# A change to a kernel

A Trainium2 kernel in raw Bass. Each change is traced through the code before it is run; then its result is given, and at the end why.

## The inputs

From the reference program:

~~~python
kernel_name = 'mk_flamingo_gated_d1_seqx_r4_95759a'
_drawn_inputs = setup_inputs
def setup_inputs(seed: int=0):
    np.random.seed(seed)
    _w = jnp.asarray
    def _rec_inputs():
        import jax
        import jax.numpy as jnp
        _rk = jax.random.key(seed)
        x = 7.22e-05 + 1 * jax.random.normal(jax.random.fold_in(_rk, 1), (16, 128, 512), jnp.float32)
        _lenS = 128 - jax.random.randint(jax.random.fold_in(_rk, 7), (16,), 0, max(1, 128 // 4) + 1, jnp.int32)
        _lenS2 = 128 - jax.random.randint(jax.random.fold_in(_rk, 8), (16,), 0, max(1, 128 // 4) + 1, jnp.int32)
        _ctx_2048P = jax.random.normal(jax.random.fold_in(_rk, 11), (16, 16, 512), jnp.float32)
        _ctx_2048c = jax.random.dirichlet(jax.random.fold_in(_rk, 511), 0.3 * jnp.ones((16,), jnp.float32), (16, 128))
        _ctx_2048t = jnp.einsum('bsk,bkd->bsd', _ctx_2048c, _ctx_2048P)
        _ctx_2048t = _ctx_2048t * jax.lax.rsqrt(jnp.mean(jnp.square(_ctx_2048t)) + 1e-12) * 0.953939
        ctx_2048 = 4.13588e-05 + 0.999923 * (_ctx_2048t + 0.3 * jax.random.normal(jax.random.fold_in(_rk, 611), (16, 128, 512), jnp.float32))
        _g = jax.random.normal(jax.random.fold_in(_rk, 9001), (2, 1), jnp.float32)
        _g = jnp.sign(_g) * jnp.maximum(jnp.abs(_g), 1.0) + (_g == 0) * 1.0
        g_xattn = _g[0]
        g_ffn = _g[1]
        return (x, ctx_2048, g_xattn, g_ffn)
    x, ctx_2048, g_xattn, g_ffn = _rec_inputs()
    def _L0_xattn_setup():
        import jax, jax.numpy as jnp
        import numpy as np
        N_HEAD = 8
        key = jax.random.key(seed)
        k1, k2, k3 = jax.random.split(key, 3)
        b, d, m = (4, 256, 512)
        c, n = (256, 512)
        q = jax.random.normal(k1, (b, d, m), dtype=jnp.float32)
        k = jax.random.normal(k2, (d // d * b, d, n), dtype=jnp.float32).reshape(b, d, n)
        v = jax.random.normal(k3, (b, c, n), dtype=jnp.float32)
        return {'q': q, 'k': k, 'v': v}
    _L0_xattn_all = _L0_xattn_setup()
    _L0_xattn_in = {k: v for k, v in _L0_xattn_all.items() if k in ()}
    del _L0_xattn_all
    def _L0_ffn_setup():
        import jax, jax.numpy as jnp
        import numpy as np
        B, S, H, E = (4, 512, 512, 8)
        key = jax.random.key(seed)
        k_x, k_wg, k_w, k_b = jax.random.split(key, 4)
        x = jax.random.normal(k_x, (B, S, H), dtype=jnp.float32)
        wg = jax.random.normal(k_wg, (H, E), dtype=jnp.float32) * (1.0 / np.sqrt(H))
        W = jax.random.normal(k_w, (E, H, H), dtype=jnp.float32) * (1.0 / np.sqrt(H))
        b = jax.random.normal(k_b, (E, H), dtype=jnp.float32) * 0.01
        return {'x': x, 'wg': wg, 'W': W, 'b': b}
    _L0_ffn_all = _L0_ffn_setup()
    _L0_ffn_in = {k: v for k, v in _L0_ffn_all.items() if k in ('wg', 'W', 'b')}
    del _L0_ffn_all
    return {'x': x, 'ctx_2048': ctx_2048, 'g_xattn': g_xattn, 'g_ffn': g_ffn, 'L0_ffn_wg': _L0_ffn_in['wg'], 'L0_ffn_W': _L0_ffn_in['W'], 'L0_ffn_b': _L0_ffn_in['b']}
def setup_inputs(seed=0):
    import zlib
    import numpy as np
    out = dict(_drawn_inputs(seed))
    spreads = {}
    factors = {'L0_ffn_b': 8.0}
    for name, (base, spread) in spreads.items():
        noise = np.random.default_rng([zlib.crc32(name.encode()), seed]).standard_normal(out[name].shape)
        drawn = base * np.exp(spread * noise) if base else spread * noise
        out[name] = jnp.asarray(drawn.astype(out[name].dtype))
    for name, factor in factors.items():
        out[name] = (out[name] * factor).astype(out[name].dtype)
    return out
~~~

## The kernel

This version passes the check below. Parts that the changes do not touch are left out, as marked.

~~~python
import concourse.bass as bass
from concourse import mybir
from contextlib import ExitStack
F32, BF16, I32, U32 = mybir.dt.float32, mybir.dt.bfloat16, mybir.dt.int32, mybir.dt.uint32
ALU = mybir.AluOpType
ACT = mybir.ActivationFunctionType
AX = mybir.AxisListType
NB, ROWS, DM = 16, 128, 512
NH, DH = 8, 16
NG, NJ = 2, 4
NC = DM // 128
STEPS = NG * NC
NP = 3
TERMS = 6
KS = TERMS * DH
KA = 128
EPS = 1e-5
NE = 8
NT = NB * ROWS
CAP = NT
TILE, ENTRY = 128, 32
NSLOT = NT // TILE + NE - 1
GROUPS = ((0, 8), (8, 12), (12, 14), (14, 16))
ROUTED = (9, 13, 15, None)
def full_tiles(batches):
    return -(-(batches * ROWS - (TILE - 1) * NE) // TILE)
PHASES = ((1, 0, full_tiles(12)), (2, full_tiles(12), full_tiles(14) - full_tiles(12)),
          (3, full_tiles(14), NSLOT - full_tiles(14)))
FIRST_LATE = PHASES[2][1]
NONE = 2 * NT
REC = 2 * DM
NREC = 4
MAGIC = 1.5 * 2.0 ** 23
RING_FIRST, RING_BATCH = 33, 34
DVE_BATCH, POOL_BATCH = 2, 15
def phase_of(s):
    return next(n for n, (_, first, slots) in enumerate(PHASES) if first <= s < first + slots)
class Batch:
    def __init__(self, i, p):
        self.i, self.p = i + p // 2, p % 2
        self.b = self.i * 2 + self.p
    def known(self, b):
        return isinstance(self.b, int) and self.b == b
    def plus(self, n):
        return Batch(self.i, self.p + n) if n >= 0 else Batch(self.i - 1, self.p + n + 2)
class Chain:
    def __init__(self, eng, sem):
        self.eng, self.sem, self.base, self.n = eng, sem, 0, 0
    def add(self, op):
        op.then_inc(self.sem, 1)
        self.n += 1
    def settle(self):
        self.eng.wait_ge(self.sem, self.base + self.n)
def wait(eng, sem, value):
    if not isinstance(value, int) or value > 0:
        eng.wait_ge(sem, value)
def stand_alone(eng):
    eng.nop(nofuse=True)
class Turns:
    def __init__(self, base):
        self.base = base
        self.odd = base if isinstance(base, int) else RING_FIRST
    def at(self, n):
        return self.base + n
    def slot(self, n):
        return (self.odd + n) % 2
    def free(self, n):
        return self.base + (n - 1)
def ring_of(B):
    return Turns(B.b * RING_BATCH + RING_FIRST)
def build(nc, x_rows, x_perm, k_perm, v_t, w_t, wg_t, bias, g_attn, g_ffn, out):
    ctx = ExitStack()
    with ctx:
        def sb(name, shape, dt=F32):
            return ctx.enter_context(nc.sbuf_tensor(name, shape, dt))
        def sem(name):
            return ctx.enter_context(nc.semaphore(name))
        parts_dram = nc.dram_tensor("parts_dram", [NB, 2, NP, ROWS, DM], BF16, kind="Internal").ap()
        recs_dram = nc.dram_tensor("recs_dram", [NT, REC], F32, kind="Internal").ap()
        table_dram = nc.dram_tensor("table_dram", [NE * CAP, 2], I32, kind="Internal").ap()
# ... lines 81 to 86 left out
        gates = sb("gates", [128, 4])
# ... lines 88 to 103 left out
        xp_in, k_in, qn = (prep[:, n * DM:(n + 1) * DM] for n in range(3))
        resid = prep[:, 3 * DM:5 * DM].rearrange("p (s m) -> p s m", s=2)
        parts = prep[:, 5 * DM:].bitcast(BF16).rearrange("p (s t m) -> p s t m", s=2, t=NP)
        v_in = sb("v_in", [128, NC, NG, NJ, DH])
        x_in = sb("x_in", [128, DM])
        stacks = sb("stacks", [128, 2, 2, NG, NJ, DM], BF16)
        q_stack, k_stack = stacks[:, :, 0], stacks[:, :, 1]
        v_ones = sb("v_ones", [128, 2, NC, NG, NJ, 2 * DH])
        neg_max = sb("neg_max", [128, NG, NJ, NC])
# ... lines 113 to 166 left out
        ps_scores = ctx.enter_context(nc.psum_tensor("ps_scores", [128, 2, 2, DM], F32))
        ps_ring = ctx.enter_context(nc.psum_tensor("ps_ring", [128, 2, DM], F32))
        ps_pv = ctx.enter_context(nc.psum_tensor("ps_pv", [128, NG, DM], F32))
        ps_y = ps_scores[:, 0]
        ps_xt = ps_scores[:, 1]
        consts_in = sem("consts_in")
        table_set = sem("table_set")
        xk_in = sem("xk_in")
        pads_in = sem("pads_in")
        v_loaded = sem("v_loaded")
        x_loaded = sem("x_loaded")
        w_loaded = sem("w_loaded")
        parts_out = sem("parts_out")
        stack_in = [[sem(f"stack_in{p}{g}") for g in range(NG)] for p in range(2)]
        shift_in = [sem(f"shift_in{g}") for g in range(NG)]
        rec_out = [sem(f"rec_out{p}") for p in range(2)]
        table_out = sem("table_out")
        pool_const = sem("pool_const")
        dve_const = sem("dve_const")
        gates_ready = sem("gates_ready")
        ln1_stats, ln1_rstd, qn_ready = sem("ln1_stats"), sem("ln1_rstd"), sem("qn_ready")
        high_cast, mid_cast = sem("high_cast"), sem("mid_cast")
        rest_ready, low_ready = sem("rest_ready"), sem("low_ready")
        v_ready = sem("v_ready")
        ring_full, ring_free = sem("ring_full"), sem("ring_free")
        rows_full, rows_taken = sem("rows_full"), sem("rows_taken")
        logits_full, logits_taken = sem("logits_full"), sem("logits_taken")
        ranks_full, ranks_taken = sem("ranks_full"), sem("ranks_taken")
# ... lines 195 to 208 left out
        f_xt_full, f_xt_ready = sem("f_xt_full"), sem("f_xt_ready")
        y_full, y_ready = sem("y_full"), sem("y_ready")
        y_stored = [sem(f"y_stored{r}") for r in range(NREC)]
        STACK_CONSTS, VALUE_CONSTS = 2, 3
        DVE_CONSTS = 20
        BIAS_CLEAR = VALUE_CONSTS + 7
        POOL_CONSTS = 14
        block = ctx.enter_context(nc.Block())
        start_turns = Turns(0)
        rows_bank, ranks_bank = ps_pv[:, 0], ps_pv[:, 1]
        def rounds(eng, emit, after_first=None):
# ... lines 220 to 222 left out
            with eng.Fori(1, 4) as i:
                for p in range(2):
                    B = Batch(i, p)
# ... lines 226 to 235 left out
        def _(sp):
            def load_rows_keys(B):
                wait(sp, rest_ready, B.b * 2)
                if not isinstance(B.b, int):
                    stand_alone(sp)
                sp.dma_start(xp_in[:], x_perm[bass.ds(B.b, 1)].rearrange("o p m -> (o p) m")).then_inc(xk_in, 16)
                sp.dma_start(k_in[:], k_perm[bass.ds(B.b, 1)].rearrange("o p m -> (o p) m")).then_inc(xk_in, 16)
            def load_values(B):
                wait(sp, v_ready, B.b)
                if not isinstance(B.b, int):
                    stand_alone(sp)
                sp.dma_start(v_in[:].rearrange("p c g j d -> p (c g j d)"),
                             v_t[bass.ds(B.b, 1)].rearrange("o p m -> (o p) m")).then_inc(v_loaded, 16)
            def load_residual(B):
                wait(sp, x1_done, B.b)
                if not isinstance(B.b, int):
                    stand_alone(sp)
                sp.dma_start(x_in[:], x_rows[bass.ds(B.b, 1)].rearrange("o p m -> (o p) m")).then_inc(x_loaded, 16)
            def load_stack(B, g):
                wait(sp, parts_out, B.b * 16 + 16)
                if not isinstance(B.b, int):
                    stand_alone(sp)
                wait(sp, scores_ready, B.b * (2 * STEPS) + (STEPS * (g + 1) - 4 * STEPS))
                if not isinstance(B.b, int):
                    stand_alone(sp)
                mine = parts_dram[bass.ds(B.b, 1)].rearrange("o s t (c g j) m -> s (o g) t c (j m)", g=NG, j=NJ)
                for t, (first, n) in enumerate(((0, 3), (3, 2), (5, 1))):
                    sp.dma_start(q_stack[first * DH:(first + n) * DH, B.p, g].rearrange("p j m -> p (j m)"),
                                 mine[0, g, t].unsqueeze(0).to_broadcast([n, DH, NJ * DM])
                                 ).then_inc(stack_in[B.p][g], 16)
                for first, n in ((0, 3), (3, 2), (5, 1)):
                    sp.dma_start(k_stack[first * DH:(first + n) * DH, B.p, g].rearrange("p j m -> p (j m)"),
                                 mine[1, g, 0:n].rearrange("t c m -> (t c) m")).then_inc(stack_in[B.p][g], 16)
            def load_weights(B):
                n = NC * NE * DM // NB
                for piece in range(2):
                    sp.dma_start(w_sb[:].rearrange("p c e n -> p (c e n)")[:, bass.ds(B.b * (2 * n) + piece * n, n)],
                                 w_t[bass.ds(B.b * 2 + piece, 1)].rearrange("o p n -> (o p) n")).then_inc(w_loaded, 16)
            def store_record(B):
                sp.wait_ge(xn2_ready, B.b + 1)
                stand_alone(sp)
                sp.dma_start(recs_dram[bass.ds(B.b * ROWS, ROWS)], rec[:, B.p]).then_inc(rec_out[B.p], 16)
            load_rows_keys(Batch(0, 0))
            sp.dma_start(gates[:, 0:1], g_attn.partition_broadcast(128)).then_inc(consts_in, 16)
            sp.dma_start(gates[:, 1:2], g_ffn.partition_broadcast(128)).then_inc(consts_in, 16)
            sp.dma_start(wg_sb[:].rearrange("p c e -> p (c e)"), wg_t).then_inc(consts_in, 16)
            load_values(Batch(0, 0))
            load_rows_keys(Batch(0, 1))
            sp.wait_ge(dve_const, STACK_CONSTS)
            sp.dma_start(stacks[KS:KA, 1].rearrange("p s g j m -> p (s g j m)"),
                         stacks[KS:KA, 0].rearrange("p s g j m -> p (s g j m)")).then_inc(pads_in, 16)
            for g in range(NG):
                load_stack(Batch(0, 0), g)
            load_rows_keys(Batch(1, 0))
            for g in range(NG):
                load_stack(Batch(0, 1), g)
            sp.wait_ge(pool_const, POOL_CONSTS)
            sp.dma_start(table_dram.rearrange("(k p) o -> k (p o)", p=128), none_i[:]).then_inc(table_set, 16)
            sp.wait_ge(dve_const, BIAS_CLEAR)
            for j in range(3):
                sp.dma_start(bias_rows[32 * j:32 * j + NE], bias.rearrange("(e n) -> e n", e=NE)).then_inc(bias_in, 16)
            load_values(Batch(0, 1))
            load_rows_keys(Batch(1, 1))
            def emit(B, prev, prev2, nxt, prep):
                if not isinstance(B.b, int) or B.b < NB // 2:
                    load_weights(B)
                if prev2:
                    store_record(B.plus(-2))
                stack = not isinstance(B.b, int) or B.b + 2 < NB
                load_residual(B)
                if stack:
                    load_stack(B.plus(2), 0)
                if not isinstance(B.b, int) or B.b + 4 < NB:
                    load_rows_keys(B.plus(4))
                if stack:
                    load_stack(B.plus(2), 1)
                    load_values(B.plus(2))
# ... lines 313 to 316 left out
        def _(pool):
# ... lines 318 to 353 left out
            def rstd1(B):
                wait(pool, qn_ready, B.b)
                rstd(B, ln1_stats, mv1, rs1, ln1_rstd, float(DH))
            def rstd2(B):
                wait(pool, xn2_ready, B.b)
                rstd(B, ln2_stats, mv2, rs2, ln2_rstd, 1.0)
            def copy_values(B):
                pool.wait_ge(v_loaded, B.b * 16 + 16)
                wait(pool, pv_done, (B.b - 1) * STEPS)
                stand_alone(pool)
                chain.add(nc.gpsimd.tensor_copy(v_ones[:, B.p, :, 0, :, 0:DH], v_in[:, :, 0]))
                nc.gpsimd.tensor_copy(v_ones[:, B.p, :, 1, :, DH:2 * DH], v_in[:, :, 1]).then_inc(v_ready, 1)
            def rests(B):
                for n, (s, src) in enumerate(((1, k_in), (0, qn))):
                    pool.wait_ge(high_cast, B.b * 2 + (n + 1))
                    wait(pool, low_ready, B.b * 2)
                    nc.gpsimd.tensor_tensor(resid[:, s], src[:], parts[:, s, 0], ALU.subtract).then_inc(rest_ready, 1)
            def lows(B):
                for n, s in enumerate((1, 0)):
                    pool.wait_ge(mid_cast, B.b * 2 + (n + 1))
                    nc.gpsimd.tensor_tensor(parts[:, s, 2], resid[:, s], parts[:, s, 1], ALU.subtract).then_inc(low_ready, 1)
                pool.wait_ge(low_ready, B.b * 2 + 2)
                pool.dma_start(parts_dram[bass.ds(B.b, 1)].rearrange("o s t p m -> p (o s t) m"),
                               parts[:].rearrange("p s t m -> p (s t) m")).then_inc(parts_out, 16)
            def add_attention(B):
                pool.wait_ge(high_read, B.b + 1)
                chain.add(nc.gpsimd.tensor_tensor(num[:], low_num[:], high_num[:], ALU.add))
                chain.settle()
                pool.wait_ge(recip_ready, B.b + 1)
                pool.wait_ge(x_loaded, B.b * 16 + 16)
                wait(pool, rec_out[B.p], B.i * 16)
                if not isinstance(B.b, int):
                    stand_alone(pool)
                chain.add(nc.gpsimd.tensor_tensor(num[:], num[:], den[:], ALU.mult))
                chain.settle()
                nc.gpsimd.tensor_tensor(rec[:, B.p, DM:2 * DM], num[:], x_in[:], ALU.add).then_inc(x1_done, 1)
            def split_maxima(B, g):
                if g == 1:
                    pool.wait_ge(ring_free, ring_of(B).at(1 if B.known(NB - 1) else 2))
                else:
                    pool.wait_ge(ring_free, start_turns.at(18) if B.known(0) else ring_of(B.plus(-1)).at(19))
                stand_alone(pool)
                chain.add(nc.gpsimd.tensor_copy(shift_parts[:, g, 0], shift[:, g]))
                chain.settle()
                chain.add(nc.gpsimd.tensor_tensor(shift_rest[:, g], shift[:, g], shift_parts[:, g, 0], ALU.subtract))
                chain.settle()
                if not isinstance(B.b, int):
                    stand_alone(pool)
                chain.add(nc.gpsimd.tensor_copy(shift_parts[:, g, 1], shift_rest[:, g]))
                chain.settle()
                nc.gpsimd.tensor_tensor(shift_parts[:, g, 2], shift_rest[:, g], shift_parts[:, g, 1],
                                        ALU.subtract).then_inc(shift_ready, 1)
            def load_shift(B, g):
                pool.wait_ge(shift_ready, B.b * 2 + (g + 1))
                stand_alone(pool)
                for t in range(NP):
                    pool.dma_start(q_stack[KS + t:KS + t + 1, B.p, g].rearrange("o j (c m) -> o (j c) m", c=NC),
                                 shift_parts[:, g, t]).then_inc(shift_in[g], 16)
            def number_places(group):
# ... lines 413 to 417 left out
                pool.wait_ge(gates_found, group + 1)
            def store_tokens(first, last):
                for b in range(first, last):
                    pool.indirect_dma_start(table_dram, bass.IndirectOffsetOnAxis(ap=dest_i[:, b:b + 1], axis=0),
                                            entries[:, b], None).then_inc(table_out, 16)
# ... lines 423 to 454 left out
            def records_stored(batches):
                for p in range(2):
                    pool.wait_ge(rec_out[p], 16 * batches // 2)
# ... lines 458 to 465 left out
            def scatter(s):
                phase, r = phase_of(s), s % NREC
                col = s - PHASES[phase][1]
                pool.wait_ge(y_ready, s + 1)
                pool.indirect_dma_start(out, bass.IndirectOffsetOnAxis(ap=token_cols[:, phase, col:col + 1], axis=0),
                                        y_out[r], None,
                                        bounds_check=NT - 1, oob_is_err=False).then_inc(y_stored[r], 16)
            for n in range(3):
                B = Batch(n // 2, n % 2)
                rstd1(B)
                rests(B)
                lows(B)
                if n == 0:
                    pool.wait_ge(dve_const, VALUE_CONSTS)
                    copy_values(B)
            split_maxima(Batch(0, 0), 0)
            load_shift(Batch(0, 0), 0)
            def end(B):
                split_maxima(B, 1)
                load_shift(B, 1)
                spread_sums(B.plus(-1), 1)
                number_places(2)
                store_tokens(*GROUPS[2])
                rstd2(B.plus(-1))
                records_stored(GROUPS[1][1])
                pool.wait_ge(cols_ready, 1)
                for s in range(NREC):
                    gather(s)
                spread_sums(B, 0)
                read_slots(1)
            def emit(B, prev, prev2, nxt, prep):
                if B.known(NB - 1):
                    return end(B)
                split_maxima(B, 1)
                load_shift(B, 1)
                if prep:
                    rstd1(B.plus(3))
                if prev:
                    spread_sums(B.plus(-1), 1)
                    add_attention(B.plus(-1))
                if prep:
                    rests(B.plus(3))
                if prev:
                    rstd2(B.plus(-1))
                if B.known(ROUTED[1] + 1):
                    store_tokens(GROUPS[1][0] + 2, GROUPS[1][1])
                split_maxima(B.plus(1), 0)
                load_shift(B.plus(1), 0)
                if prep:
                    lows(B.plus(3))
                copy_values(B.plus(1))
                if B.known(ROUTED[0]):
                    pool.wait_ge(table_set, 16)
                    number_places(0)
                if isinstance(B.b, int) and ROUTED[0] <= B.b < ROUTED[0] + 4:
                    store_tokens(2 * (B.b - ROUTED[0]), 2 * (B.b - ROUTED[0]) + 2)
                if B.known(ROUTED[1]):
                    number_places(1)
                    store_tokens(GROUPS[1][0], GROUPS[1][0] + 2)
                spread_sums(B, 0)
                if B.known(ROUTED[1] + 1):
                    read_slots(0)
                if B.known(1):
                    split_bias()
# ... lines 530 to 548 left out
            for r in range(NREC):
                pool.wait_ge(y_stored[r], 16 * len(range(r, NSLOT, NREC)))
        @block.scalar
        def _(act):
            act.wait_ge(consts_in, 16 * 3)
            nc.scalar.activation(gates[:, 2:4], gates[:, 0:2], ACT.Tanh).then_inc(gates_ready, 1)
            def norm1(B):
                act.wait_ge(ln1_rstd, B.b + 1)
                wait(act, rest_ready, B.b * 2)
                nc.scalar.activation(qn[:], xp_in[:], ACT.Identity, bias=rs1[:, 2:3], scale=rs1[:, 1:2]).then_inc(qn_ready, 1)
            def norm2(B):
                act.wait_ge(ln2_rstd, B.b + 1)
                nc.scalar.activation(rec[:, B.p, 0:DM], rec[:, B.p, DM:2 * DM], ACT.Identity, bias=rs2[:, 2:3],
                                     scale=rs2[:, 1:2]).then_inc(xn2_ready, 1)
            def take_rows(B):
                act.wait_ge(rows_full, B.b + 1)
                nc.scalar.copy(xt[:].rearrange("p c n -> p (c n)"), rows_bank).then_inc(rows_taken, 1)
            def cast_high(B, s):
                src, ready, value = ((qn, qn_ready, B.b + 1), (k_in, xk_in, B.b * 32 + 32))[s]
                act.wait_ge(ready, value)
                wait(act, parts_out, B.b * 16)
                nc.scalar.copy(parts[:, s, 0], src[:]).then_inc(high_cast, 1)
            def cast_mid(B):
                for n, s in enumerate((1, 0)):
                    act.wait_ge(rest_ready, B.b * 2 + (n + 1))
                    nc.scalar.copy(parts[:, s, 1], resid[:, s]).then_inc(mid_cast, 1)
            def read_low(B):
                act.wait_ge(pv_done, B.b * STEPS + NC)
                wait(act, x1_done, B.b)
                nc.scalar.mul(low_num[:], ps_pv[:, 0], low_gate[:]).then_inc(low_read, 1)
            def read_high(B):
                act.wait_ge(high_turned, B.b + 1)
                nc.scalar.mul(high_num[:], ps_pv[:, 1], high_gate[:]).then_inc(high_read, 1)
            def exp_gates(group):
                first, end = GROUPS[group]
                act.wait_ge(top_ready, group + 1)
                nc.scalar.activation(gate_exp[:, first:end], below_top[:, first:end], ACT.Exp).then_inc(gate_summed, 1)
            def evacuate(s, bank):
                act.wait_ge(f_xt_full, s + 1)
                wait(act, y_full, s - 1)
                nc.scalar.copy(f_xt[:, s % 2].rearrange("p c n -> p (c n)"), bank).then_inc(f_xt_ready, 1)
            def exps(B, k):
                for jp in range(2):
                    act.wait_ge(scores_ready, B.b * (2 * STEPS) + (2 * k + jp + 1))
                    if jp == 0:
                        wait(act, pv_done, B.b * STEPS + (k - 1))
                    nc.scalar.activation(probs[:, k % 2, 2 * jp:2 * jp + 2], ps_scores[:, jp], ACT.Exp).then_inc(exp_done, 1)
            for n in range(3):
                B = Batch(n // 2, n % 2)
                cast_high(B, 1)
                norm1(B)
                cast_high(B, 0)
                cast_mid(B)
            act.wait_ge(dve_const, DVE_CONSTS)
            def emit(B, prev, prev2, nxt, prep):
                end = B.known(NB - 1)
                for k in range(STEPS):
                    exps(B, k)
                    if k == 1 and end:
                        exp_gates(2)
                    if k == 1 and prev:
                        read_high(B.plus(-1))
                    if k == 1 and prep:
                        norm1(B.plus(3))
                    if k == 2 and prep:
                        cast_high(B.plus(3), 1)
                        cast_high(B.plus(3), 0)
                    if k == 3 and prep:
                        cast_mid(B.plus(3))
                    for group in range(2):
                        if k == 2 and B.known(ROUTED[group]):
                            exp_gates(group)
                    if k == 5:
                        read_low(B)
                    if k == (5 if end else 4) and prev:
                        norm2(B.plus(-1))
                    if k == 7 and prev:
                        take_rows(B.plus(-1))
# ... lines 627 to 635 left out
        @block.vector
        def _(dve):
            chain = Chain(dve, dve_chain)
            first_steps = [lambda: nc.vector.memset(stacks[KS:KA, 0].rearrange("p s g j m -> p (s g j m)"), 0.0),
                           lambda: nc.vector.memset(stacks[KS:KS + NP, 0, 1].rearrange("p g j m -> p (g j m)"), 1.0),
                           lambda: nc.vector.memset(v_ones[:].rearrange("p a c g j d -> p (a c g j d)"), 1.0)]
            steps = [lambda: nc.vector.memset(low_half[:], 0.0)]
            steps += [lambda j=j: nc.vector.memset(low_half[32 * j:32 * j + DH], 1.0) for j in range(NJ)]
            steps += [lambda: nc.vector.tensor_scalar(high_half[:], low_half[:], -1.0, 1.0, ALU.mult, ALU.add),
# ... lines 645 to 649 left out
            steps += [lambda j=j: nc.vector.memset(part[32 * j:32 * j + 32], float(j)) for j in range(NJ)]
            steps += [lambda: nc.vector.tensor_scalar(low_gate[:], low_half[:], gates[:, 2:3], None, ALU.mult),
                      lambda: nc.vector.tensor_scalar(high_gate[:], high_half[:], gates[:, 2:3], None, ALU.mult)]
            assert len(first_steps) == VALUE_CONSTS and len(first_steps + steps) == DVE_CONSTS
            def set_constants(steps, first):
                for n, step in enumerate(steps):
                    step().then_inc(dve_const, 1)
                    dve.wait_ge(dve_const, first + n + 1)
            def maximum(u, n, k, c):
                g, j = divmod(k, NJ)
                dve.wait_ge(ring_full, u.at(n + 1))
                nc.vector.tensor_reduce(neg_max[:, g, j, c:c + 1], ps_ring[:, u.slot(n)], AX.X, ALU.max,
                                        negate=True).then_inc(ring_free, 1)
            def take_maxima(B, u, n, g):
                dve.wait_ge(ring_full, u.at(n + 1))
                wait(dve, shift_in[g], B.b * 48)
                nc.vector.tensor_copy(shift[:, g], ps_ring[0:NJ * NC, u.slot(n), 0:128]).then_inc(ring_free, 1)
            def stats1(B):
                dve.wait_ge(xk_in, B.b * 32 + 32)
                chain.add(nc.vector.bn_stats(st1[:], xp_in[:]))
            def mean1(B):
                chain.settle()
                stand_alone(dve)
                nc.vector.bn_aggr(mv1[:], st1[:]).then_inc(ln1_stats, 1)
# ... lines 674 to 685 left out
            def turn_back(B):
                dve.wait_ge(spread, B.b * 2 + 2)
                wait(dve, x1_done, B.b)
                nc.vector.transpose(den[:], recip_turned[:]).then_inc(recip_ready, 1)
            def stats2(B):
                dve.wait_ge(x1_done, B.b + 1)
                chain.add(nc.vector.bn_stats(st2[:], rec[:, B.p, DM:2 * DM]))
            def mean2(B):
                chain.settle()
                stand_alone(dve)
                nc.vector.bn_aggr(mv2[:], st2[:]).then_inc(ln2_stats, 1)
# ... lines 697 to 700 left out
            def wide(ap, n, e):
                return ap.unsqueeze(2).to_broadcast([128, n, e])
            def each(ap, n):
                return ap.unsqueeze(1).to_broadcast([128, n, NE])
# ... lines 705 to 800 left out
            def combine(s, bank):
                phase, r = phase_of(s), s % NREC
                col = s - PHASES[phase][1]
                dve.wait_ge(y_full, s + 1)
                wait(dve, y_stored[r], s // NREC * 16)
                nc.vector.scalar_tensor_tensor(y_out[r], bank, gate_cols[:, phase, col:col + 1],
                                               recs_in[r][:, DM:2 * DM], ALU.mult, ALU.add).then_inc(y_ready, 1)
            stats1(Batch(0, 0))
            mean1(Batch(0, 0))
            set_constants(first_steps, 0)
            stats1(Batch(0, 1))
            mean1(Batch(0, 1))
            dve.wait_ge(gates_ready, 1)
            set_constants(steps, VALUE_CONSTS)
            for e in range(NE):
                chain.add(nc.vector.memset(up_to[:, e, 0:e + 1], 1.0))
            dve.wait_ge(pool_const, POOL_CONSTS)
            chain.add(nc.vector.scalar_tensor_tensor(slot_iota[:], part[:], -32.0, slot_iota[:], ALU.mult, ALU.add))
            chain.settle()
            n = 0
            for k in range(STEPS):
                for c in range(NC):
                    maximum(start_turns, n, k, c)
                    n += 1
                    if (k, c) == (NC, 0):
                        take_maxima(Batch(0, 0), start_turns, n, 0)
                        n += 1
                if k == 2:
                    stats1(Batch(1, 0))
                    mean1(Batch(1, 0))
            def add_attention(B):
                dve.wait_ge(high_read, B.b + 1)
                chain.add(nc.vector.tensor_tensor(num[:], low_num[:], high_num[:], ALU.add))
                chain.settle()
                dve.wait_ge(recip_ready, B.b + 1)
                dve.wait_ge(x_loaded, B.b * 16 + 16)
                dve.wait_ge(rec_out[B.p], B.i * 16)
                chain.add(nc.vector.tensor_tensor(num[:], num[:], den[:], ALU.mult))
                chain.settle()
                nc.vector.tensor_tensor(rec[:, B.p, DM:2 * DM], num[:], x_in[:], ALU.add).then_inc(x1_done, 1)
                stats2(B)
                mean2(B)
            def end(B):
                take_maxima(B, ring_of(B), 0, 1)
                turn_sums(B.plus(-1), 1)
                take_logits(B.plus(-2))
                invert_sums(B.plus(-1), 1)
                take_columns(0)
                find_experts(2)
                turn_back(B.plus(-1))
                take_ranks(2, ps_ring[:, 0])
                find_gates(2)
                add_attention(B.plus(-1))
                name_experts(0)
                take_tiles(0)
                count_tiles(1)
                find_blocks(1)
                name_experts(1)
                take_tiles(1)
                turn_sums(B, 0)
                invert_sums(B, 0)
# ... lines 862 to 934 left out
        def _(pe):
            def scores_for_max(B, u, n, k, chunks=range(NC)):
                g, j = divmod(k, NJ)
                if j == 0 and 0 in chunks:
                    pe.wait_ge(stack_in[B.p][g], B.i * (16 * 6) + 16 * 6)
                for c in chunks:
                    wait(pe, ring_free, u.free(n + c))
                    nc.tensor.matmul(ps_ring[:, u.slot(n + c)], q_stack[0:KS, B.p, g, j, c * 128:(c + 1) * 128],
                                     k_stack[0:KS, B.p, g, j], start=True, stop=True).then_inc(ring_full, 1)
            def turn_maxima(B, u, n, g):
                pe.wait_ge(ring_free, u.free(max(n, 1)))
                nc.tensor.transpose(ps_ring[0:NJ * NC, u.slot(n), 0:128], neg_max[:, g].rearrange("p j c -> p (j c)"),
                                    identity[:]).then_inc(ring_full, 1)
            def scores(B, k, jp):
                g, c = divmod(k, NC)
                if c == 0 and jp == 0:
                    pe.wait_ge(shift_in[g], B.b * 48 + 48)
                    if B.known(0) or B.known(1):
                        pe.wait_ge(pads_in, 16)
                wait(pe, exp_done, B.b * (2 * STEPS) + (2 * k + jp - 1))
                for j in (2 * jp, 2 * jp + 1):
                    last = nc.tensor.matmul(ps_scores[:, jp, j % 2], k_stack[0:KA, B.p, g, j, c * 128:(c + 1) * 128],
                                            q_stack[0:KA, B.p, g, j], start=True, stop=True)
                last.then_inc(scores_ready, 1)
            def values(B, k):
                g, c = divmod(k, NC)
                pe.wait_ge(exp_done, B.b * (2 * STEPS) + (2 * k + 2))
                if k == 0:
                    pe.wait_ge(v_ready, B.b + 1)
                if c == 0:
                    wait(pe, (low_turned, high_read)[g], B.b)
# ... lines 966 to 1007 left out
            def expert(s, between=None):
# ... lines 1009 to 1024 left out
                last.then_inc(y_full, 1)
            pe.wait_ge(pool_const, POOL_CONSTS)
            pe.wait_ge(dve_const, STACK_CONSTS)
            pe.wait_ge(consts_in, 16 * 3)
            n = 0
            for k in range(STEPS):
                for c in range(NC):
                    scores_for_max(Batch(0, 0), start_turns, n - c, k, (c,))
                    n += 1
                    if (k, c) == (NC, 0):
                        turn_maxima(Batch(0, 0), start_turns, n, 0)
                        n += 1
            def emit(B, prev, prev2, nxt, prep):
                u, n = ring_of(B), 0
                for k in range(STEPS):
                    scores(B, k, 0)
                    if nxt:
                        scores_for_max(B.plus(1), u, n, k, (0,))
                        n += 1
                    if k == 0:
                        turn_maxima(B, u, n, 1)
                        n += 1
                    if k == NC and nxt:
                        turn_maxima(B.plus(1), u, n, 0)
                        n += 1
                    scores(B, k, 1)
                    if nxt:
                        scores_for_max(B.plus(1), u, n - 1, k, (1, 2))
                        n += 2
                    if k > 0:
                        values(B, k - 1)
                    elif prev:
                        values(B.plus(-1), STEPS - 1)
                    for group in range(2):
                        if k == 3 and B.known(ROUTED[group]):
                            pe.wait_ge(high_read, B.b)
                            rank(group, ranks_bank)
                    if k == 2 and B.known(ROUTED[2]):
                        rank(2, ps_ring[:, 0])
                    if k == 7 and prev:
                        turn_rows(B.plus(-1))
                    if nxt:
                        scores_for_max(B.plus(1), u, n - 3, k, (3,))
                        n += 1
                    if k == 0 and prev2:
                        route(B.plus(-2))
# ... lines 1071 to 1078 left out
            def turn_next(s):
                wait(pe, f_xt_ready, s)
                turn_slot(s + 1, ps_xt[:, (s + 1) % 2])
# ... lines 1082 to 1094 left out
def kernel(x, ctx_2048, g_xattn, g_ffn, L0_ffn_wg, L0_ffn_W, L0_ffn_b):
# ... lines 1096 to 1101 left out
    def feature_first(a):
        return a.reshape(NB, NJ, NG, DH, DM).transpose(0, 3, 2, 1, 4).reshape(NB, ROWS, DM)
# ... lines 1104 to 1117 left out
    args = {name: nc.dram_tensor(name, a.shape, mb.dt.from_np(a.dtype), kind="ExternalInput").ap()
            for name, a in arrays.items()}
    out = nc.dram_tensor("out", [NT, DM], F32, kind="ExternalOutput").ap()
# ... lines 1121 to 1124 left out
~~~

## The check

Each version is built for the chip and then run in the instruction-level simulator with its race detector on. The run must end, and the outputs must be finite and agree with the reference within bounds. A version can fail by a data race, a semaphore race, a deadlock, NaN or inf, wrong values, a read of memory that it has not written, or a refusal by the build. The simulator fills memory that was never written with NaN and refuses most reads of bytes that still belong to an earlier tile.

## Change 1, to the kernel above

~~~diff
--- before.py
+++ after.py
@@ -31,7 +31,7 @@
 REC = 2 * DM
 NREC = 4
 MAGIC = 1.5 * 2.0 ** 23
-RING_FIRST, RING_BATCH = 33, 34
+RING_FIRST, RING_BATCH = 1, 34
 DVE_BATCH, POOL_BATCH = 2, 15
 def phase_of(s):
     return next(n for n, (_, first, slots) in enumerate(PHASES) if first <= s < first + slots)
@@ -176,7 +176,7 @@
         v_loaded = sem("v_loaded")
         x_loaded = sem("x_loaded")
         w_loaded = sem("w_loaded")
-        parts_out = sem("parts_out")
+        keys_out, queries_out, parts_out = sem("keys_out"), sem("queries_out"), sem("parts_out")
         stack_in = [[sem(f"stack_in{p}{g}") for g in range(NG)] for p in range(2)]
         shift_in = [sem(f"shift_in{g}") for g in range(NG)]
         rec_out = [sem(f"rec_out{p}") for p in range(2)]
@@ -188,6 +188,8 @@
         high_cast, mid_cast = sem("high_cast"), sem("mid_cast")
         rest_ready, low_ready = sem("rest_ready"), sem("low_ready")
         v_ready = sem("v_ready")
+        ones_set = sem("ones_set")
+        start_full, start_free = sem("start_full"), sem("start_free")
         ring_full, ring_free = sem("ring_full"), sem("ring_free")
         rows_full, rows_taken = sem("rows_full"), sem("rows_taken")
         logits_full, logits_taken = sem("logits_full"), sem("logits_taken")
@@ -209,9 +211,10 @@
         f_xt_full, f_xt_ready = sem("f_xt_full"), sem("f_xt_ready")
         y_full, y_ready = sem("y_full"), sem("y_ready")
         y_stored = [sem(f"y_stored{r}") for r in range(NREC)]
-        STACK_CONSTS, VALUE_CONSTS = 2, 3
-        DVE_CONSTS = 20
-        BIAS_CLEAR = VALUE_CONSTS + 7
+        STACK_CONSTS = 1
+        DVE_CONSTS = 18
+        BIAS_CLEAR = STACK_CONSTS + 7
+        START_PAIRS = 2 * STEPS
         POOL_CONSTS = 14
         block = ctx.enter_context(nc.Block())
         start_turns = Turns(0)
@@ -251,21 +254,29 @@
                 if not isinstance(B.b, int):
                     stand_alone(sp)
                 sp.dma_start(x_in[:], x_rows[bass.ds(B.b, 1)].rearrange("o p m -> (o p) m")).then_inc(x_loaded, 16)
+            def load_key_stack(B, g):
+                mine = parts_dram[bass.ds(B.b, 1)].rearrange("o s t (c g j) m -> s (o g) t c (j m)", g=NG, j=NJ)
+                for first, n in ((0, 3), (3, 2), (5, 1)):
+                    sp.dma_start(k_stack[first * DH:(first + n) * DH, B.p, g].rearrange("p j m -> p (j m)"),
+                                 mine[1, g, 0:n].rearrange("t c m -> (t c) m")).then_inc(stack_in[B.p][g], 16)
+            def load_query_stack(B, g):
+                mine = parts_dram[bass.ds(B.b, 1)].rearrange("o s t (c g j) m -> s (o g) t c (j m)", g=NG, j=NJ)
+                for t, (first, n) in enumerate(((0, 3), (3, 2), (5, 1))):
+                    sp.dma_start(q_stack[first * DH:(first + n) * DH, B.p, g].rearrange("p j m -> p (j m)"),
+                                 mine[0, g, t].unsqueeze(0).to_broadcast([n, DH, NJ * DM])
+                                 ).then_inc(stack_in[B.p][g], 16)
             def load_stack(B, g):
-                wait(sp, parts_out, B.b * 16 + 16)
+                wait(sp, parts_out, B.b * 16)
                 if not isinstance(B.b, int):
                     stand_alone(sp)
                 wait(sp, scores_ready, B.b * (2 * STEPS) + (STEPS * (g + 1) - 4 * STEPS))
                 if not isinstance(B.b, int):
                     stand_alone(sp)
-                mine = parts_dram[bass.ds(B.b, 1)].rearrange("o s t (c g j) m -> s (o g) t c (j m)", g=NG, j=NJ)
-                for t, (first, n) in enumerate(((0, 3), (3, 2), (5, 1))):
-                    sp.dma_start(q_stack[first * DH:(first + n) * DH, B.p, g].rearrange("p j m -> p (j m)"),
-                                 mine[0, g, t].unsqueeze(0).to_broadcast([n, DH, NJ * DM])
-                                 ).then_inc(stack_in[B.p][g], 16)
-                for first, n in ((0, 3), (3, 2), (5, 1)):
-                    sp.dma_start(k_stack[first * DH:(first + n) * DH, B.p, g].rearrange("p j m -> p (j m)"),
-                                 mine[1, g, 0:n].rearrange("t c m -> (t c) m")).then_inc(stack_in[B.p][g], 16)
+                load_query_stack(B, g)
+                load_key_stack(B, g)
+            def store_first_parts(s, out_sem):
+                sp.wait_ge(low_ready, 2 - s)
+                sp.dma_start(parts_dram[0, s].rearrange("t p m -> p t m"), parts[:, s]).then_inc(out_sem, 16)
             def load_weights(B):
                 n = NC * NE * DM // NB
                 for piece in range(2):
@@ -280,13 +291,20 @@
             sp.dma_start(gates[:, 1:2], g_ffn.partition_broadcast(128)).then_inc(consts_in, 16)
             sp.dma_start(wg_sb[:].rearrange("p c e -> p (c e)"), wg_t).then_inc(consts_in, 16)
             load_values(Batch(0, 0))
+            store_first_parts(1, keys_out)
             load_rows_keys(Batch(0, 1))
+            store_first_parts(0, queries_out)
+            sp.wait_ge(keys_out, 16)
+            load_key_stack(Batch(0, 0), 0)
+            sp.wait_ge(queries_out, 16)
+            load_query_stack(Batch(0, 0), 0)
+            load_key_stack(Batch(0, 0), 1)
+            load_query_stack(Batch(0, 0), 1)
+            load_rows_keys(Batch(1, 0))
             sp.wait_ge(dve_const, STACK_CONSTS)
+            sp.wait_ge(ones_set, 1)
             sp.dma_start(stacks[KS:KA, 1].rearrange("p s g j m -> p (s g j m)"),
                          stacks[KS:KA, 0].rearrange("p s g j m -> p (s g j m)")).then_inc(pads_in, 16)
-            for g in range(NG):
-                load_stack(Batch(0, 0), g)
-            load_rows_keys(Batch(1, 0))
             for g in range(NG):
                 load_stack(Batch(0, 1), g)
             sp.wait_ge(pool_const, POOL_CONSTS)
@@ -391,7 +409,7 @@
                 if g == 1:
                     pool.wait_ge(ring_free, ring_of(B).at(1 if B.known(NB - 1) else 2))
                 else:
-                    pool.wait_ge(ring_free, start_turns.at(18) if B.known(0) else ring_of(B.plus(-1)).at(19))
+                    pool.wait_ge(ring_free, start_turns.at(1) if B.known(0) else ring_of(B.plus(-1)).at(19))
                 stand_alone(pool)
                 chain.add(nc.gpsimd.tensor_copy(shift_parts[:, g, 0], shift[:, g]))
                 chain.settle()
@@ -405,6 +423,8 @@
                                         ALU.subtract).then_inc(shift_ready, 1)
             def load_shift(B, g):
                 pool.wait_ge(shift_ready, B.b * 2 + (g + 1))
+                if B.known(0):
+                    pool.wait_ge(pads_in, 16)
                 stand_alone(pool)
                 for t in range(NP):
                     pool.dma_start(q_stack[KS + t:KS + t + 1, B.p, g].rearrange("o j (c m) -> o (j c) m", c=NC),
@@ -470,16 +490,22 @@
                 pool.indirect_dma_start(out, bass.IndirectOffsetOnAxis(ap=token_cols[:, phase, col:col + 1], axis=0),
                                         y_out[r], None,
                                         bounds_check=NT - 1, oob_is_err=False).then_inc(y_stored[r], 16)
-            for n in range(3):
-                B = Batch(n // 2, n % 2)
-                rstd1(B)
-                rests(B)
-                lows(B)
-                if n == 0:
-                    pool.wait_ge(dve_const, VALUE_CONSTS)
-                    copy_values(B)
+            rstd1(Batch(0, 0))
+            pool.wait_ge(ln1_rstd, 1)
+            pool.wait_ge(dve_const, STACK_CONSTS)
+            nc.gpsimd.memset(stacks[KS:KS + NP, 0, 1].rearrange("p g j m -> p (g j m)"), 1.0).then_inc(ones_set, 1)
+            pool.wait_ge(ones_set, 1)
+            nc.gpsimd.memset(v_ones[:].rearrange("p a c g j d -> p (a c g j d)"), 1.0).then_inc(ones_set, 1)
+            pool.wait_ge(ones_set, 2)
+            copy_values(Batch(0, 0))
+            rstd1(Batch(0, 1))
+            rests(Batch(0, 1))
+            lows(Batch(0, 1))
             split_maxima(Batch(0, 0), 0)
             load_shift(Batch(0, 0), 0)
+            rstd1(Batch(1, 0))
+            rests(Batch(1, 0))
+            lows(Batch(1, 0))
             def end(B):
                 split_maxima(B, 1)
                 load_shift(B, 1)
@@ -550,8 +576,6 @@
                 pool.wait_ge(y_stored[r], 16 * len(range(r, NSLOT, NREC)))
         @block.scalar
         def _(act):
-            act.wait_ge(consts_in, 16 * 3)
-            nc.scalar.activation(gates[:, 2:4], gates[:, 0:2], ACT.Tanh).then_inc(gates_ready, 1)
             def norm1(B):
                 act.wait_ge(ln1_rstd, B.b + 1)
                 wait(act, rest_ready, B.b * 2)
@@ -566,11 +590,13 @@
             def cast_high(B, s):
                 src, ready, value = ((qn, qn_ready, B.b + 1), (k_in, xk_in, B.b * 32 + 32))[s]
                 act.wait_ge(ready, value)
-                wait(act, parts_out, B.b * 16)
+                wait(act, parts_out, B.b * 16 - 16)
+                if B.known(1):
+                    act.wait_ge((queries_out, keys_out)[s], 16)
                 nc.scalar.copy(parts[:, s, 0], src[:]).then_inc(high_cast, 1)
-            def cast_mid(B):
-                for n, s in enumerate((1, 0)):
-                    act.wait_ge(rest_ready, B.b * 2 + (n + 1))
+            def cast_mid(B, sides=(1, 0)):
+                for s in sides:
+                    act.wait_ge(rest_ready, B.b * 2 + (2 - s))
                     nc.scalar.copy(parts[:, s, 1], resid[:, s]).then_inc(mid_cast, 1)
             def read_low(B):
                 act.wait_ge(pv_done, B.b * STEPS + NC)
@@ -593,7 +619,14 @@
                     if jp == 0:
                         wait(act, pv_done, B.b * STEPS + (k - 1))
                     nc.scalar.activation(probs[:, k % 2, 2 * jp:2 * jp + 2], ps_scores[:, jp], ACT.Exp).then_inc(exp_done, 1)
-            for n in range(3):
+            cast_high(Batch(0, 0), 1)
+            cast_mid(Batch(0, 0), (1,))
+            norm1(Batch(0, 0))
+            cast_high(Batch(0, 0), 0)
+            cast_mid(Batch(0, 0), (0,))
+            act.wait_ge(consts_in, 16 * 3)
+            nc.scalar.activation(gates[:, 2:4], gates[:, 0:2], ACT.Tanh).then_inc(gates_ready, 1)
+            for n in range(1, 3):
                 B = Batch(n // 2, n % 2)
                 cast_high(B, 1)
                 norm1(B)
@@ -636,9 +669,7 @@
         @block.vector
         def _(dve):
             chain = Chain(dve, dve_chain)
-            first_steps = [lambda: nc.vector.memset(stacks[KS:KA, 0].rearrange("p s g j m -> p (s g j m)"), 0.0),
-                           lambda: nc.vector.memset(stacks[KS:KS + NP, 0, 1].rearrange("p g j m -> p (g j m)"), 1.0),
-                           lambda: nc.vector.memset(v_ones[:].rearrange("p a c g j d -> p (a c g j d)"), 1.0)]
+            first_steps = [lambda: nc.vector.memset(stacks[KS:KA, 0].rearrange("p s g j m -> p (s g j m)"), 0.0)]
             steps = [lambda: nc.vector.memset(low_half[:], 0.0)]
             steps += [lambda j=j: nc.vector.memset(low_half[32 * j:32 * j + DH], 1.0) for j in range(NJ)]
             steps += [lambda: nc.vector.tensor_scalar(high_half[:], low_half[:], -1.0, 1.0, ALU.mult, ALU.add),
@@ -650,7 +681,7 @@
             steps += [lambda j=j: nc.vector.memset(part[32 * j:32 * j + 32], float(j)) for j in range(NJ)]
             steps += [lambda: nc.vector.tensor_scalar(low_gate[:], low_half[:], gates[:, 2:3], None, ALU.mult),
                       lambda: nc.vector.tensor_scalar(high_gate[:], high_half[:], gates[:, 2:3], None, ALU.mult)]
-            assert len(first_steps) == VALUE_CONSTS and len(first_steps + steps) == DVE_CONSTS
+            assert len(first_steps) == STACK_CONSTS and len(first_steps + steps) == DVE_CONSTS
             def set_constants(steps, first):
                 for n, step in enumerate(steps):
                     step().then_inc(dve_const, 1)
@@ -805,27 +836,35 @@
                 wait(dve, y_stored[r], s // NREC * 16)
                 nc.vector.scalar_tensor_tensor(y_out[r], bank, gate_cols[:, phase, col:col + 1],
                                                recs_in[r][:, DM:2 * DM], ALU.mult, ALU.add).then_inc(y_ready, 1)
+            def first_rest(s, src):
+                dve.wait_ge(high_cast, 2 - s)
+                nc.vector.tensor_tensor(resid[:, s], src[:], parts[:, s, 0], ALU.subtract).then_inc(rest_ready, 1)
+            def first_low(s):
+                dve.wait_ge(mid_cast, 2 - s)
+                nc.vector.tensor_tensor(parts[:, s, 2], resid[:, s], parts[:, s, 1], ALU.subtract).then_inc(low_ready, 1)
+            set_constants(first_steps, 0)
             stats1(Batch(0, 0))
             mean1(Batch(0, 0))
-            set_constants(first_steps, 0)
+            first_rest(1, k_in)
+            first_low(1)
+            first_rest(0, qn)
+            first_low(0)
             stats1(Batch(0, 1))
             mean1(Batch(0, 1))
             dve.wait_ge(gates_ready, 1)
-            set_constants(steps, VALUE_CONSTS)
+            set_constants(steps, STACK_CONSTS)
             for e in range(NE):
                 chain.add(nc.vector.memset(up_to[:, e, 0:e + 1], 1.0))
             dve.wait_ge(pool_const, POOL_CONSTS)
             chain.add(nc.vector.scalar_tensor_tensor(slot_iota[:], part[:], -32.0, slot_iota[:], ALU.mult, ALU.add))
             chain.settle()
-            n = 0
-            for k in range(STEPS):
-                for c in range(NC):
-                    maximum(start_turns, n, k, c)
-                    n += 1
-                    if (k, c) == (NC, 0):
-                        take_maxima(Batch(0, 0), start_turns, n, 0)
-                        n += 1
-                if k == 2:
+            for n in range(START_PAIRS):
+                g, j = divmod(n // 2, NJ)
+                dve.wait_ge(start_full, n + 1)
+                nc.vector.tensor_reduce(neg_max[:, g, j, 2 * (n % 2):2 * (n % 2) + 2], ps_scores[:, n % 2], AX.X, ALU.max,
+                                        negate=True).then_inc(start_free, 1)
+                if n == START_PAIRS // 2:
+                    take_maxima(Batch(0, 0), start_turns, 0, 0)
                     stats1(Batch(1, 0))
                     mean1(Batch(1, 0))
             def add_attention(B):
@@ -942,7 +981,9 @@
                     nc.tensor.matmul(ps_ring[:, u.slot(n + c)], q_stack[0:KS, B.p, g, j, c * 128:(c + 1) * 128],
                                      k_stack[0:KS, B.p, g, j], start=True, stop=True).then_inc(ring_full, 1)
             def turn_maxima(B, u, n, g):
-                pe.wait_ge(ring_free, u.free(max(n, 1)))
+                if B.known(0):
+                    pe.wait_ge(start_free, START_PAIRS // NG * (g + 1))
+                wait(pe, ring_free, u.free(n))
                 nc.tensor.transpose(ps_ring[0:NJ * NC, u.slot(n), 0:128], neg_max[:, g].rearrange("p j c -> p (j c)"),
                                     identity[:]).then_inc(ring_full, 1)
             def scores(B, k, jp):
@@ -951,6 +992,8 @@
                     pe.wait_ge(shift_in[g], B.b * 48 + 48)
                     if B.known(0) or B.known(1):
                         pe.wait_ge(pads_in, 16)
+                if B.known(0) and k == 0:
+                    pe.wait_ge(start_free, START_PAIRS - 1 + jp)
                 wait(pe, exp_done, B.b * (2 * STEPS) + (2 * k + jp - 1))
                 for j in (2 * jp, 2 * jp + 1):
                     last = nc.tensor.matmul(ps_scores[:, jp, j % 2], k_stack[0:KA, B.p, g, j, c * 128:(c + 1) * 128],
@@ -1026,14 +1069,18 @@
             pe.wait_ge(pool_const, POOL_CONSTS)
             pe.wait_ge(dve_const, STACK_CONSTS)
             pe.wait_ge(consts_in, 16 * 3)
-            n = 0
-            for k in range(STEPS):
-                for c in range(NC):
-                    scores_for_max(Batch(0, 0), start_turns, n - c, k, (c,))
-                    n += 1
-                    if (k, c) == (NC, 0):
-                        turn_maxima(Batch(0, 0), start_turns, n, 0)
-                        n += 1
+            for n in range(START_PAIRS):
+                k, h = divmod(n, 2)
+                g, j = divmod(k, NJ)
+                if j == 0 and h == 0:
+                    pe.wait_ge(stack_in[0][g], 16 * 6)
+                wait(pe, start_free, n - 1)
+                for c in (2 * h, 2 * h + 1):
+                    last = nc.tensor.matmul(ps_scores[:, n % 2, c % 2], q_stack[0:KS, 0, g, j, c * 128:(c + 1) * 128],
+                                            k_stack[0:KS, 0, g, j], start=True, stop=True)
+                last.then_inc(start_full, 1)
+                if n == START_PAIRS // 2:
+                    turn_maxima(Batch(0, 0), start_turns, 0, 0)
             def emit(B, prev, prev2, nxt, prep):
                 u, n = ring_of(B), 0
                 for k in range(STEPS):
~~~

### Trace

1. Hunks in diff order.
- `RING_FIRST` goes from 33 to 1, moving every `ring_full`/`ring_free` value from `ring_of`.
- New semaphores are `keys_out`, `queries_out`, `ones_set`, `start_full` and `start_free`. `STACK_CONSTS` is 1, `DVE_CONSTS` is 18, `BIAS_CLEAR` is 1+7, and `START_PAIRS` is 16.
- SP: the stack loads are split into key and query parts. Batch 0's parts are stored by SP, `parts_out` thresholds drop by 16, and the pads DMA moves later.
- Pool: `split_maxima` waits for `start_turns.at(1)`, `load_shift` gains a `pads_in` wait, the ones and `v_ones` memsets move to Pool, and the prologue is reordered.
- ACT: tanh comes later, `cast_high` has new waits, and `cast_mid` takes sides.
- DVE: it does batch 0's rests and lows. The start maxima are 16 paired reductions over `ps_scores`.
- PE: `turn_maxima` waits change, `scores` gains a `start_free` wait, and the start matmuls go to `ps_scores`.

2. Constants. Old `first_steps` held 3 of 20, so `steps` holds 17, and 1+17 = 18 matches the assert. `bias_rows` is cleared seven steps into `steps` either way. Whether unseen lines still name `VALUE_CONSTS` is left out.

3. Batch 0 parts. ACT `cast_high(0,1)` brings `high_cast` to 1. DVE `first_rest(1, k_in)` waits `high_cast` 1 and brings `rest_ready` to 1. ACT `cast_mid` side 1 waits 1 and brings `mid_cast` to 1. `first_low(1)` waits 1 and brings `low_ready` to 1. SP's `store_first_parts(1, keys_out)` waits `low_ready` 2-1 = 1, so all three terms of `parts[:, 1]` are written. Side 0 follows with thresholds of 2. Does Pool's `rest_ready` increment 3 race DVE's first two? Pool `rests(Batch(0, 1))` waits `high_cast` 3 and `low_ready` 2, which follow both. That is ordered.

4. Reuse of `parts` by batch 1. `cast_high(1,1)` waits `xk_in` 64 and `keys_out` 16; side 0 waits `queries_out` 16. Batch 2 waits `parts_out` 2*16-16 = 16, which is batch 1's store, the first to increment it. `load_stack(B)` waits B*16: 16 for batch 1, 32 for batch 2, 240 for batch 15. These agree with a count that lacks batch 0. For batch 0, SP waits `keys_out` before loading keys and `queries_out` before loading queries. Each stack semaphore gets 6 DMAs, 96 in all.

5. Pads and ones. DVE zeroes `stacks[KS:KA, 0]` and increments `dve_const` to 1. Pool waits 1 and writes three rows of ones. SP waits both before copying to side 1. `load_shift(Batch(0, 0), 0)` would overwrite rows the pads DMA reads; the new `pool.wait_ge(pads_in, 16)` closes that. Pool's `v_ones` memset is waited through `ones_set` 2 before `copy_values`. Both memsets write SBUF, which Pool may do.

6. Is there a cycle in the prologue? SP's pads DMA sits after `load_rows_keys(Batch(1, 0))`, which waits `rest_ready` 4. That comes from Pool's `rests(Batch(0, 1))`, placed before Pool's `pads_in` wait. Those rests need `qn` of batch 1, from `ln1_rstd` 2, from DVE `mean1(Batch(0, 1))`, from `xk_in` 64, which SP issues once `rest_ready` is 2. Tanh needs only `consts_in` and comes before ACT's batch 1 work, so DVE's `gates_ready` wait ends. Batch 2's statistics come after DVE pair 8 and `take_maxima`, both fed by batch 0's stacks. No cycle appears.

7. Start pairs. Pair n uses `ps_scores[:, n % 2]`, two banks. Pair 2 waits `start_free` 1, pair 15 waits 14, so the reduction of n-2 is done. The reduce input [128, 2, 512] gives [128, 2], matching `2 * (n % 2)` to +2 of `neg_max`. After pair 8, `turn_maxima(..., 0, 0)` waits `start_free` 16//2*1 = 8, covering all of g = 0. It writes ring slot 0 and `ring_full` becomes 1; `take_maxima` waits `at(1)` = 1. The first `scores` wait 15 and 16, the reductions of pairs 14 and 15. All of this is ordered.

8. Ring counts in emit. Batch 0 has base 1: turn n = 0 uses slot 1, never used, with `free(0)` = 0. Turn n = 1 is `turn_maxima(B, u, 1, 1)`: `start_free` 16 covers g = 1, and `ring_free` 1 covers slot 0. Middle trip, batch 7: base is 239, n = 1, wait `free(1)` = 239, which means turns 0..238, all of batch 7's maxima, are reduced. At k = 4, n = 18 waits base+17, so turns through base+16 are done; turn base+16 is k = 3, c = 3, the last g = 0 reduction. Sound.

9. Last trip, batch 15. `nxt` is false, so at k = 0 no `scores_for_max` precedes and n stays 0. Base is 15*34+1 = 511. The old line was `pe.wait_ge(ring_free, u.free(max(n, 1)))`, giving base+0, every earlier turn. The new line is `wait(pe, ring_free, u.free(n))`, giving 511-1 = 510. Turns 0..510 precede, 511 in number. Turn 510 is batch 14's n = 33: k = 7, c = 3, so g = 1, j = 3, and DVE writes `neg_max[:, 1, 3, 3:4]`. The transpose reads `neg_max[:, g]` with g = 1, that very column included. The wait of 510 is met by the reduction of turn 509. It protects the ring slot but not the input.

10. Does another wait on PE cover turn 510? `scores(B15, 0, 0)` waits `shift_in[0]` 768, which follows Pool's `split_maxima(Batch 15, 0)`, whose `ring_free` wait is `ring_of(14).at(19)` = 477+19 = 496. It also waits `exp_done` 239, which ACT reaches from `scores_ready` and `pv_done`, both from PE. `B.known(0)` is false, so `start_free` does not apply. The PE matmul of turn 510 only needed earlier frees. Lines 1071 to 1078 are left out, but the printed waits before this transpose give no edge from DVE's last reduction. The Trainium skill's architecture page says the engines run in parallel and synchronize only through semaphores, so DVE's write and PE's read of SBUF are unordered.

11. Remaining places. Pool's `at(1)` in the last batch is 512, past the transpose's evacuation, so it is right but too late to order the transpose. Chain counts in the Pool and DVE prologues are unchanged: the same number of adds, only moved.

12. Weighing: the prologue rewiring holds. The dropped `max(n, 1)` leaves the last batch's g = 1 transpose reading `neg_max` with one reduction possibly outstanding. The missing order exists on every schedule, so the race detector is expected to report it even if the values come out right. No earlier fault was found; the forecast is a data race on `neg_max`.

Verdict before the run: it fails with a data race (chance of passing: 8 in 100).

### Result

The version failed with a data race.

~~~text
RaceCondition: Single-core race (core 0)
WRITE(neg_max) without proper synchronization with prior op READ(neg_max) which is PE instruction #1634, but this WRITE is only synchronized with PE instructions through #1631.
Prior Instruction I-6953 :  PE Matmult wait:S[ring_free]>=510 out=[dt.float32@ps_ring_set+512:[[1024, 16], [1, 128]]] in=[dt.float32@identity_set:[[128, 128], [1, 128]], dt.float32@neg_max_set+16:[[32, 128], [1, 16]]] start_tensor_calc=True stop_tensor_calc=True is_transpose=True tile_size=(128, 32) tile_position=(0, 0)  update:S[ring_full]++1
Current Instruction I-4433 : DVE TensorReduce wait:S[ring_full]>=511 out=[dt.float32@neg_max_set+31:[[32, 128], [1, 1]]] in=[dt.float32@ps_ring_set:[[1024, 128], [1, 512]]] op=AluOpType.max axis=AxisListType.X negate=True  update:S[ring_free]++1
~~~

## Trying a fix

Step 9 found this: PE transpose I-6953 waits `ring_free` 510 and reads `neg_max` from column 16, while DVE's reduction I-4433, for turn 510, writes column 31. Restoring `max(n, 1)` makes that wait 511; keeping `wait` skips the start call's zero.

~~~diff
--- before.py
+++ after.py
@@ -984,5 +984,5 @@
                 if B.known(0):
                     pe.wait_ge(start_free, START_PAIRS // NG * (g + 1))
-                wait(pe, ring_free, u.free(n))
+                wait(pe, ring_free, u.free(max(n, 1)))
                 nc.tensor.transpose(ps_ring[0:NJ * NC, u.slot(n), 0:128], neg_max[:, g].rearrange("p j c -> p (j c)"),
                                     identity[:]).then_inc(ring_full, 1)
~~~

In batch 15 the transpose now waits for 511, which the reductions of turns 0 to 510 supply without needing the transpose, so no cycle arises. Batch 0's start call gets 0 and is skipped; its input stays covered by `start_free` 8. Every other call has n of at least 1 and keeps its value. The remaining risk is a fault in the last batch or the expert phase that the early stop hid, likely small. Chance of passing: 92 in 100.

The patched version passed the check.

The pass confirms that the wait for 511 closes the race, and that no later fault stops the simulated run; the patched version was not run on a chip. This cures the fault: the transpose now follows the write of its last input. It gives up only the last batch's overlap of the transpose with that reduction. Not all of turns 0 to 510 are reductions: the transposed ones are released by the copy in `take_maxima`, and both kinds add 1 to `ring_free`. The vector engine's loop that issues batch 14's reductions is in left-out lines, so the claim that no cycle arises rested in part on them; the passing run bears it out. The rest of the change stays, and no other printed call needs mending.

## Why change 1 failed

The rule comes from the Trainium skill's architecture page: engines run in parallel and are ordered only by semaphores, so the waits that stand before an instruction must together cover its input as well as its output slot. Before the change, `u.free(max(n, 1))` gave the base itself, 543 with the `RING_FIRST` of 33, which counted the last reduction. The order is missing on a chip too: PE could read the column early and take a stale maximum into the shift.

The trace in hindsight. Step 9 decided it, and step 10 ruled out the other printed waits. The recount agrees with both. Step 2 rested in part on left-out lines for where `bias_rows` is cleared, and left open other uses of the old constant. Step 10 left lines unseen; the message confirms that they gave no order. Step 8 is loose where it calls turns 0 to 238 all reduced and all of batch 7's maxima: some of them are transposes that `take_maxima` copies out, and batch 7's turns begin at 205. Its count of 239 holds. The passing run of the patched version shows in simulation no further fault in the prologue of steps 3 to 8, though no run tested those hunks alone. The trace named no second fault.

To carry over. When a clamp is dropped from a slot-reuse wait during renumbering, check the case where the index is 0, and ask whether the same wait also ordered the instruction's input as well as its output slot.
